# A change to a kernel

A Trainium2 kernel in raw Bass. Each change is traced through the code before it is run; then its result is given, and at the end why.

## The inputs

From the reference program:

~~~python
kernel_name = 'mk_gnn_preln_d2_gnn_r32_da72ae'
_drawn_inputs = setup_inputs
def setup_inputs(seed: int=0):
    np.random.seed(seed)
    _w = jnp.asarray
    def _rec_inputs():
        import jax
        import jax.numpy as jnp
        _gk = jax.random.key(seed)
        x = -0.0002928 + 1 * jax.random.normal(jax.random.fold_in(_gk, 1), (256, 512), jnp.float32)
        src = jax.random.randint(jax.random.fold_in(_gk, 2), (8192,), 0, 256, jnp.int32)
        dst = jax.random.randint(jax.random.fold_in(_gk, 3), (8192,), 0, 256, jnp.int32)
        _o = jnp.argsort(dst, stable=True)
        src = src[_o]
        dst = dst[_o]
        return (x, src, dst)
    x, src, dst = _rec_inputs()
    def _L0_gnn_setup():
        import jax, jax.numpy as jnp
        import numpy as np
        N = 256
        D = 512
        E = 8192
        STEPS = 3
        key = jax.random.key(seed)
        k1, k2, k3 = jax.random.split(key, 3)
        x = jax.random.normal(k1, (N, D), dtype=jnp.float32)
        edge_index = jax.random.randint(k2, (2, E), 0, N, dtype=jnp.int32)
        W = jax.random.normal(k3, (D, D), dtype=jnp.float32) / np.sqrt(D)
        b = jnp.zeros((D,), dtype=jnp.float32)
        diffusion_weights = jnp.ones((STEPS + 1,), dtype=jnp.float32) / (STEPS + 1)
        return {'x': x, 'edge_index': edge_index, 'W': W, 'b': b, 'diffusion_weights': diffusion_weights}
    _L0_gnn_all = _L0_gnn_setup()
    _L0_gnn_in = {k: v for k, v in _L0_gnn_all.items() if k in ('W', 'b', 'diffusion_weights')}
    del _L0_gnn_all
    def _L1_gnn_setup():
        import jax, jax.numpy as jnp
        import numpy as np
        NUM_NODES = 256
        NUM_EDGES = 8192
        IN_C = 512
        OUT_C = 512
        key = jax.random.key(seed)
        k1, k2, k3, k4 = jax.random.split(key, 4)
        x = jax.random.normal(k1, (NUM_NODES, IN_C), dtype=jnp.float32)
        edge_index = jax.random.randint(k2, (2, NUM_EDGES), 0, NUM_NODES, dtype=jnp.int64)
        W = jax.random.normal(k3, (OUT_C, IN_C), dtype=jnp.float32) * (1.0 / np.sqrt(IN_C))
        b = jax.random.normal(k4, (OUT_C,), dtype=jnp.float32) * 0.01
        return {'x': x, 'edge_index': edge_index, 'W': W, 'b': b}
    _L1_gnn_all = _L1_gnn_setup()
    _L1_gnn_in = {k: v for k, v in _L1_gnn_all.items() if k in ('W', 'b')}
    del _L1_gnn_all
    return {'x': x, 'src': src, 'dst': dst, 'L0_gnn_W': _L0_gnn_in['W'], 'L0_gnn_b': _L0_gnn_in['b'], 'L0_gnn_diffusion_weights': _L0_gnn_in['diffusion_weights'], 'L1_gnn_W': _L1_gnn_in['W'], 'L1_gnn_b': _L1_gnn_in['b']}
def setup_inputs(seed=0):
    import zlib
    import numpy as np
    out = dict(_drawn_inputs(seed))
    spreads = {'L0_gnn_b': (0.0, 0.1), 'L0_gnn_diffusion_weights': (0.25, 0.6)}
    factors = {'L1_gnn_b': 6.683}
    for name, (base, spread) in spreads.items():
        noise = np.random.default_rng([zlib.crc32(name.encode()), seed]).standard_normal(out[name].shape)
        drawn = base * np.exp(spread * noise) if base else spread * noise
        out[name] = jnp.asarray(drawn.astype(out[name].dtype))
    for name, factor in factors.items():
        out[name] = (out[name] * factor).astype(out[name].dtype)
    return out
~~~

## The kernel

This version passes the check below. Parts that the changes do not touch are left out, as marked.

~~~python
from contextlib import ExitStack
import concourse.bass as bass
from concourse import mybir
F32 = mybir.dt.float32
BF16 = mybir.dt.bfloat16
FP16 = mybir.dt.float16
FP8 = mybir.dt.float8e5
I32 = mybir.dt.int32
U16 = mybir.dt.uint16
ALU = mybir.AluOpType
ACT = mybir.ActivationFunctionType
P = 128
EPS = 1e-5
def gnn_kernel(nc: bass.Bass, x, src, dst, w0, b0, dw, w1, b1, out):
    N, D = x.shape
    E = src.shape[0]
    NB = N // P
    DB = D // P
    CH = E // P
    BATCH = 8
    NBATCH = CH // BATCH
    GROUP_OF = [0, 0, 0, 1, 1, 1, 2, 2]
    NG = GROUP_OF[-1] + 1
    FOLD = 4096.0
    ONE8, FOLD8 = 60.0, 108.0
    ROUND = 1.5 * 2.0 ** 23 * FOLD
# ... lines 27 to 35 stand in the diff
    with ExitStack() as ctx:
        def sb(name, shape, dt):
            return ctx.enter_context(nc.sbuf_tensor(name, shape, dt))
        def sem(name):
            return ctx.enter_context(nc.semaphore(name))
        bank = [ctx.enter_context(nc.psum_tensor(f"bank{i}", [P, 512], F32)) for i in range(8)]
        count_ps = [bank[0], bank[1], bank[0]]
        h0T_ps = [bank[2], bank[3]]
        h_ps = [bank[4], bank[5]]
# ... lines 45 to 47 left out
        small_ps = bank[3]
        z0_ps = bank[2]
        z1_ps = [bank[0], bank[1]]
        w1T_ps = [bank[2], bank[3]]
# ... lines 52 to 54 left out
        x_sb = sb("x_sb", [P, NB, D], F32)
        w0_sb = sb("w0_sb", [P, DB, D], F32)
        w1_sb = sb("w1_sb", [P, DB, D], F32)
        b0_row = sb("b0_row", [P, D], F32)
        b1_row = sb("b1_row", [P, D], F32)
        dw_sb = sb("dw_sb", [P, 4], F32)
        iota_lo = sb("iota_lo", [P, SB], U16)
        iota_hi = sb("iota_hi", [P, SA, 2], U16)
        ident = sb("ident", [P, P], F32)
        ident_bf = sb("ident_bf", [P, P], BF16)
        eye = sb("eye", [P, NB, N], BF16)
        ones = sb("ones", [P, 1], BF16)
        eps = sb("eps", [P, 1], F32)
        field = sb("field", [P, 4, CH, 2], U16)
        parity = sb("parity", [P, 2, CH, 2], U16)
        upper = sb("upper", [P, CH, 2], BF16)
        byte_s = sb("byte_s", [P, CH, 2], BF16)
        shift_d = sb("shift_d", [P, CH, 2], BF16)
        byte_d = sb("byte_d", [P, CH, 2], BF16)
        hi_s = sb("hi_s", [P, CH, SA, 2], BF16)
        lo_s = sb("lo_s", [P, CH, SB], BF16)
        lov_s = sb("lov_s", [P, CH, SB], BF16)
        hi_d = sb("hi_d", [P, CH, TA, 2], BF16)
        lo_d = sb("lo_d", [P, CH, TB], BF16)
        lov_d = sb("lov_d", [P, CH, TB], BF16)
        hot_s = sb("hot_s", [P, CH, N // 2], U16)
        hot_d = sb("hot_d", [P, CH, P // 2], U16)
        rounded = sb("rounded", [P, NG, N], F32)
        low = sb("low", [P, N], BF16)
# ... lines 84 to 100 stand in the diff
        poly = sb("poly", [P, NB, N], F32)
        deg = sb("deg", [P, NB], F32)
        droot = sb("droot", [P, NB], F32)
        dinv = sb("dinv", [P, NB], F32)
        dpart = sb("dpart", [P, 3, NB], BF16)
# ... lines 106 to 130 stand in the diff
        rest = sb("rest", [P, NB, D], F32)
        o_sb = sb("o_sb", [P, NB, D], F32)
        src_in, dst_in, dw_in, b0_in, b1_in = (sem(n) for n in ("src_in", "dst_in", "dw_in", "b0_in", "b1_in"))
        x_in = [sem(f"x_in{m}") for m in range(NB)]
        w0_in = [sem(f"w0_in{k}") for k in range(2)]
        w1_in = sem("w1_in")
        iota_ok, ident_ok, eye_ok, const_ok = (sem(n) for n in ("iota_ok", "ident_ok", "eye_ok", "const_ok"))
        zero_ok, identb_ok = sem("zero_ok"), sem("identb_ok")
        own_low, own_high = sem("own_low"), sem("own_high")
        fields_ok, bytes_ok, halves_ok, lov_ok = (sem(n) for n in ("fields_ok", "bytes_ok", "halves_ok", "lov_ok"))
# ... lines 141 to 159 stand in the diff
        def _(sp):
            sp.dma_start(idx[:, 0, :], src.rearrange("(p c) -> p c", p=P)).then_inc(src_in, 16)
            for m in range(NB):
                sp.dma_start(x_sb[:, m, :], x[m * P:(m + 1) * P, :]).then_inc(x_in[m], 16)
# ... lines 164 to 166 left out
            sp.dma_start(b0_row[:], b0.rearrange("(a d) -> a d", a=1).broadcast_to([P, D])).then_inc(b0_in, 16)
            sp.dma_start(w1_sb[:], w1.rearrange("(k p) n -> p k n", p=P)).then_inc(w1_in, 16)
            sp.dma_start(b1_row[:], b1.rearrange("(a d) -> a d", a=1).broadcast_to([P, D])).then_inc(b1_in, 16)
            for m in range(NB):
                for c in range(2):
                    sp.wait_ge(o_ok, 2 * m + c + 1)
                    sp.dma_start(out[m * P:(m + 1) * P, c * HALF:(c + 1) * HALF],
                                 o_sb[:, m, c * HALF:(c + 1) * HALF]).then_inc(stored, 16)
            sp.wait_ge(stored, 16 * 2 * NB)
        @block.gpsimd
        def _(pool):
# ... lines 178 to 183 left out
            pool.iota(iota_hi[:], [[1, SA], [0, 2]], base=0, channel_multiplier=0,
                      allow_small_or_imprecise_dtypes=True).then_inc(iota_ok, 1)
            pool.memset(ident[:], 0.0).then_inc(zero_ok, 1)
            pool.memset(eye[:], 0.0).then_inc(zero_ok, 1)
            pool.memset(ones[:], 1.0).then_inc(const_ok, 1)
            pool.memset(eps[:], EPS).then_inc(const_ok, 1)
            pool.wait_ge(zero_ok, 3)
            pool.affine_select(ident[:], ident[:], pattern=[[1, P]], compare_op=ALU.not_equal, fill=1.0,
# ... lines 192 to 197 stand in the diff
            act.dma_start(dw_sb[:], dw.rearrange("(a d) -> a d", a=1).broadcast_to([P, 4])).then_inc(dw_in, 16)
            act.preload_act_table(ACT.Sqrt)
# ... lines 200 to 254 stand in the diff
                act.activation(gT[:, c], g_ps[c][:, 0:N], ACT.Copy).then_inc(gT_act, 1)
            take_w1(3)
            for m in range(NB):
                act.activation(x1[:, m], u[:, m], ACT.Copy, scale=einv[:, m:m + 1]).then_inc(x1_ok, 1)
        @block.vector
        def _(dve):
            halves = idx[:].bitcast(U16).rearrange("p s (c t) -> p s c t", t=2)
            def low_half(s):
                return halves[:, s, :, 0:1].broadcast_to([P, CH, 2])
# ... lines 264 to 274 stand in the diff
            dve.tensor_scalar(parity[:, 0], low_half(0), 1, None, ALU.bitwise_and)
            field_of(0, 0, 5, SA - 1)
            field_of(1, 0, 1, SB - 1)
            dve.wait_ge(dst_in, 16)
            dve.tensor_scalar(parity[:, 1], low_half(1), 1, None, ALU.bitwise_and).then_inc(parity_ok, 1)
            field_of(2, 1, 4, TA - 1)
            field_of(3, 1, 1, TB - 1)
            dve.tensor_scalar(upper[:], low_half(1), float(P), FOLD8 - ONE8, ALU.is_ge, ALU.mult).then_inc(fields_ok, 1)
# ... lines 283 to 305 stand in the diff
                i0 = hi[:, c].rearrange("p c a (n t) -> p c a n t", n=1).broadcast_to([P, BATCH, na, nb // 2, 2])
# ... lines 307 to 313 stand in the diff
                dve.wait_ge(rounded_ok, g + 1)
                v = count_ps[g][:, 0:N]
                if g == 0:
                    dve.tensor_scalar(flags[:, g, 1], v, FOLD, None, ALU.is_ge)
                    dve.scalar_tensor_tensor(flags[:, g, 0], rounded[:, g], ROUND, v, ALU.subtract,
                                             ALU.not_equal).then_inc(decoded, 1)
                    return
                dve.wait_ge(decoded, g)
                dve.scalar_tensor_tensor(low[:], rounded[:, g], ROUND, v, ALU.subtract,
                                         ALU.not_equal).then_inc(low_ok, 1)
# ... lines 324 to 371 stand in the diff
                                         accum_out=rowsum[:, m:m + 1]).then_inc(adj_ok, 1)
            dve.wait_ge(adj_ok, NB)
            dve.tensor_scalar(deg256[:], rowsum[:], 1.0, 1.0 / SCALE, ALU.max, ALU.mult).then_inc(deg256_ok, 1)
# ... lines 375 to 395 stand in the diff
                dve.scalar_tensor_tensor(em[:, 1, m], m2_ps[m][:, 0:N], einv[:, m:m + 1], em[:, 0, m], ALU.mult,
                                         ALU.subtract).then_inc(emlo_ok, 1)
            dve.wait_ge(dws_ok, 1)
            for m in range(NB):
# ... lines 400 to 487 stand in the diff
                                         ALU.add).then_inc(rest_ok, 1)
            for m in range(NB):
                dve.wait_ge(rest_ok, m + 1)
                for c in range(2):
                    cols = slice(c * HALF, (c + 1) * HALF)
                    dve.wait_ge(o_done, 2 * m + c + 1)
                    dve.scalar_tensor_tensor(o_sb[:, m, cols], o_ps[m][c][:, 0:HALF], dout[:, m:m + 1], rest[:, m, cols],
                                             ALU.mult, ALU.add).then_inc(o_ok, 1)
        @block.tensor
        def _(pe):
            def cols(m):
                return slice(m * P, (m + 1) * P)
# ... lines 500 to 502 left out
            for _ in range(WARMUP):
                pe.matmul(sym_ps[0][:, 0:P], ident_bf[:], ident_bf[:], start=True, stop=True)
            def turn_h0(m):
                pe.wait_ge(h0_ok, m + 1)
                for k in range(DB):
                    last = pe.transpose(h0T_ps[m][:, cols(k)], h0[:, m, cols(k)], ident[:])
                last.then_inc(h0T_done, 1)
# ... lines 510 to 520 stand in the diff
            def times_w0(m, k):
                if k == 0:
                    pe.wait_ge(h0T_ok, m + 1)
                pe.wait_ge(w0_in[k // 2], 16)
                mm = pe.matmul(h_ps[m][:, :], h0T[:, m, k], w0_sb[:, k], start=(k == 0), stop=(k == DB - 1))
                if k == DB - 1:
                    mm.then_inc(hw_done, 1)
            def count(b):
                g = GROUP_OF[b]
                first, final = b == GROUP_OF.index(g), b == NBATCH - 1 - GROUP_OF[::-1].index(g)
                pe.wait_ge(hot_ok, b + 1)
                if first and g >= 2:
                    pe.wait_ge(decoded, g - 1)
                for c in range(b * BATCH, (b + 1) * BATCH):
                    mm = pe.matmul(count_ps[g][:, 0:N], hot_d8[:, c, :], hot_s8[:, c, :],
# ... lines 536 to 550 stand in the diff
                for k in range(NB):
                    last = pe.matmul(sym_ps[m][:, cols(k)], of[:, k, cols(m)], ident_bf[:],
                                     start=False, stop=(final and k == NB - 1))
                return last
            pe.wait_ge(decoded, NG - 1)
            for m in range(NB):
                add_both(m, prior, True, False)
            times_w0(1, 0)
            pe.wait_ge(own_low, 1)
            pe.wait_ge(own_high, 1)
            for m in range(NB):
                add_both(m, own[:], False, True).then_inc(sym_done, 1)
            times_w0(1, 1)
            pe.wait_ge(adj_ok, NB)
# ... lines 565 to 571 stand in the diff
            times_w0(1, 2)
            for m in range(NB):
                for k in range(NB):
                    pe.wait_ge(emhi_ok, k + 1)
                    pe.matmul(m3_ps[m][:, 0:N], adj[:, k, cols(m)], em[:, 0, k], start=(k == 0), stop=False)
                    pe.wait_ge(emlo_ok, k + 1)
                    mm = pe.matmul(m3_ps[m][:, 0:N], adj[:, k, cols(m)], em[:, 1, k], start=False, stop=(k == NB - 1))
                mm.then_inc(m3_done, 1)
# ... lines 580 to 585 stand in the diff
            mm.then_inc(deg_done, 1)
            for k in range(NB):
                pe.wait_ge(poly_ok, k + 1)
                pe.wait_ge(hw_ok, k + 1)
                mm = pe.matmul(z0_ps[:, :], poly[:, k, cols(0)], hw[:, k], start=(k == 0), stop=(k == NB - 1))
            mm.then_inc(z_done, 1)
            for c in range(2):
                for k in range(NB):
                    mm = pe.matmul(z1_ps[c][:, 0:HALF], poly[:, k, cols(1)], hw[:, k, c * HALF:(c + 1) * HALF],
                                   start=(k == 0), stop=(k == NB - 1))
                mm.then_inc(z_done, 1)
# ... lines 597 to 605 stand in the diff
                    for part, ready in ((0, h1hi_ok), (1, h1lo_ok)):
                        if c % 2 == 0:
                            pe.wait_ge(ready, 2 * k + c // 2 + 1)
                        mm = pe.matmul(g_ps[c][:, 0:N], h1[:, part, k, cols(c)], loop[:, k],
# ... lines 610 to 619 stand in the diff
                mm = pe.matmul(o_ps[m][c][:, 0:HALF], gT[:, k, cols(m)], w1T[:, k, c * HALF:(c + 1) * HALF],
                               start=(k == 0), stop=(k == DB - 1))
                if k == DB - 1:
                    mm.then_inc(o_done, 1)
            for k in range(DB):
                pe.wait_ge((gT_act, gT_dve)[k % 2], k // 2 + 1)
                pe.wait_ge(w1T_ok, k + 1)
# ... lines 627 to 647 left out
~~~

## The check

Each version is built for the chip and then run in the instruction-level simulator with its race detector on. The run must end, and the outputs must be finite and agree with the reference within bounds. A version can fail by a data race, a semaphore race, a deadlock, NaN or inf, wrong values, a read of memory that it has not written, or a refusal by the build. The simulator fills memory that was never written with NaN and refuses most reads of bytes that still belong to an earlier tile.

## Change 1, to the kernel above

~~~diff
--- before.py
+++ after.py
@@ -27,9 +27,8 @@
     assert NB == 2 and len(GROUP_OF) == NBATCH
     assert max(GROUP_OF.count(g) for g in range(NG)) * BATCH * P < FOLD
     assert GROUP_OF.count(NG - 1) * BATCH * P <= FOLD / 2
-    PARTS = 2
     HALF = D // 2
-    WARMUP = 60
+    WARMUP = 50
     SCALE = 256.0
     SA, SB = 8, 16
     TA, TB = 8, 8
@@ -84,17 +83,22 @@
         flags = sb("flags", [P, NG - 1, NB, N], BF16)
         prior = flags[:, NG - 2]
         own = sb("own", [P, NB, N], BF16)
-        prior_loop = sb("prior_loop", [P, NB, N], BF16)
+        prior_eye = sb("prior_eye", [P, NB, N], BF16)
+        total = sb("total", [P, NB, N], BF16)
+        absent = sb("absent", [P, NB, N], BF16)
         loop = sb("loop", [P, NB, N], BF16)
         adj = sb("adj", [P, NB, N], BF16)
         rowsum = sb("rowsum", [P, NB], F32)
         deg256 = sb("deg256", [P, NB], F32)
         e256 = sb("e256", [P, NB], F32)
+        e_hi = sb("e_hi", [P, NB], FP16)
+        e_lo = sb("e_lo", [P, NB], F32)
         einv = sb("einv", [P, NB], F32)
         ea = sb("ea", [P, 2, NB, N], FP16)
         em = sb("em", [P, 2, NB, N], FP16)
         w0deg = sb("w0deg", [P, NB], F32)
         dws = sb("dws", [P, 2], F32)
+        eye_w0 = sb("eye_w0", [P, NB, N], F32)
         adj_w1 = sb("adj_w1", [P, NB, N], F32)
         poly_a = sb("poly_a", [P, NB, N], F32)
         poly_b = sb("poly_b", [P, NB, N], F32)
@@ -106,25 +110,27 @@
         drest = sb("drest", [P, 2, NB], F32)
         rowsq = sb("rowsq", [P, NB], F32)
         dscale = sb("dscale", [P, NB], F32)
+        dscaled = sb("dscaled", [P, NB], F32)
         dbias = sb("dbias", [P, NB], F32)
         igain = sb("igain", [P, NB], F32)
         dout = sb("dout", [P, NB], F32)
-        bsum = sb("bsum", [P, NB], F32)
         beta = sb("beta", [P, NB], F32)
-        stat0_sb = sb("stat0_sb", [P, NB, 6], F32)
-        stat1_sb = sb("stat1_sb", [P, NB, 2, 6], F32)
-        mv = sb("mv", [P, 2, NB, 2], F32)
+        scratch = sb("scratch", [P, 5, D], F32)
+        negmean = sb("negmean", [P, 2, NB], F32)
+        sumsq = sb("sumsq", [P, 2, NB], F32)
         std = sb("std", [P, NB], F32)
         rstd = sb("rstd", [P, NB], F32)
+        usum = sb("usum", [P, 1], F32)
+        stat1_sb = sb("stat1_sb", [P, 2, 6], F32)
+        mv = sb("mv", [P, 2], F32)
         gain = sb("gain", [P, NB], F32)
-        shift = sb("shift", [P, 2, NB], F32)
         h0 = sb("h0", [P, NB, D], F32)
         h0T = sb("h0T", [P, NB, DB, P], F32)
         w1T = sb("w1T", [P, DB, D], F32)
         hw = sb("hw", [P, NB, D], F32)
         xd = sb("xd", [P, NB, D], F32)
         u = sb("u", [P, NB, D], F32)
-        y = sb("y", [P, NB, D], F32)
+        centred = sb("centred", [P, NB, D], F32)
         h1 = sb("h1", [P, 2, NB, D], FP16)
         gT = sb("gT", [P, DB, N], F32)
         x1 = sb("x1", [P, NB, D], F32)
@@ -141,19 +147,24 @@
         parity_ok, act_bytes = sem("parity_ok"), sem("act_bytes")
         hot_ok = sem("hot_ok")
         counted, rounded_ok, decoded, low_ok = (sem(n) for n in ("counted", "rounded_ok", "decoded", "low_ok"))
-        stat0, mv0, std0, rstd0, shift0, h0_ok = (sem(n) for n in ("stat0", "mv0", "std0", "rstd0", "shift0", "h0_ok"))
+        negmean0, sumsq0, std0, rstd0, h0_ok = (sem(n) for n in ("negmean0", "sumsq0", "std0", "rstd0", "h0_ok"))
         h0T_done, h0T_ok, w1T_done, w1T_ok = (sem(n) for n in ("h0T_done", "h0T_ok", "w1T_done", "w1T_ok"))
         hw_done, hw_ok = sem("hw_done"), sem("hw_ok")
-        sym_done, adj_ok, loop_ok, deg256_ok, e256_ok = (sem(n) for n in ("sym_done", "adj_ok", "loop_ok", "deg256_ok", "e256_ok"))
+        sym_done, adj_ok, deg256_ok, e256_ok, ehi_ok, elo_ok = (
+            sem(n) for n in ("sym_done", "adj_ok", "deg256_ok", "e256_ok", "ehi_ok", "elo_ok"))
+        eahi_act = sem("eahi_act")
+        prior_eye_ok, total_ok, absent_ok, loop_ok = (
+            sem(n) for n in ("prior_eye_ok", "total_ok", "absent_ok", "loop_ok"))
         eahi_ok, ealo_ok, einv_ok, m2_done, emhi_ok, emlo_ok, m3_done = (
             sem(n) for n in ("eahi_ok", "ealo_ok", "einv_ok", "m2_done", "emhi_ok", "emlo_ok", "m3_done"))
-        adjw_ok, polya_ok, polyb_ok, poly_ok, w0deg_ok, dws_ok, xd_ok = (
-            sem(n) for n in ("adjw_ok", "polya_ok", "polyb_ok", "poly_ok", "w0deg_ok", "dws_ok", "xd_ok"))
-        deg_done, deg_ok, droot_ok, dinv_ok, dpart_ok, beta_done, beta_ok, dscale_ok, rowsq_ok = (
-            sem(n) for n in ("deg_done", "deg_ok", "droot_ok", "dinv_ok", "dpart_ok", "beta_done", "beta_ok", "dscale_ok", "rowsq_ok"))
-        z_done, u_ok, stat1, mv1, igain_ok, gain_ok, shift1 = (
-            sem(n) for n in ("z_done", "u_ok", "stat1", "mv1", "igain_ok", "gain_ok", "shift1"))
-        y_ok, h1hi_ok, h1lo_ok, g_done, gT_act, gT_dve = (sem(n) for n in ("y_ok", "h1hi_ok", "h1lo_ok", "g_done", "gT_act", "gT_dve"))
+        eyew_ok, adjw_ok, polya_ok, polyb_ok, poly_ok, w0deg_ok, dws_ok, xd_ok = (
+            sem(n) for n in ("eyew_ok", "adjw_ok", "polya_ok", "polyb_ok", "poly_ok", "w0deg_ok", "dws_ok", "xd_ok"))
+        deg_done, deg_ok, droot_ok, dinv_ok, dpart_ok, beta_done, beta_ok, dscale_ok, rowsq_ok, dbias_ok, dout_ok = (
+            sem(n) for n in ("deg_done", "deg_ok", "droot_ok", "dinv_ok", "dpart_ok", "beta_done", "beta_ok",
+                             "dscale_ok", "rowsq_ok", "dbias_ok", "dout_ok"))
+        z_done, u_ok, negmean1, sumsq1, stat1, mv1, igain_ok, gain_ok = (
+            sem(n) for n in ("z_done", "u_ok", "negmean1", "sumsq1", "stat1", "mv1", "igain_ok", "gain_ok"))
+        centred_ok, h1hi_ok, h1lo_ok, g_done, gT_act, gT_dve = (sem(n) for n in ("centred_ok", "h1hi_ok", "h1lo_ok", "g_done", "gT_act", "gT_dve"))
         x1_ok, rest_ok, o_done, o_ok, stored = (sem(n) for n in ("x1_ok", "rest_ok", "o_done", "o_ok", "stored"))
         block = ctx.enter_context(nc.Block())
         @block.sync
@@ -192,6 +203,35 @@
                                base=0, channel_multiplier=-1).then_inc(ident_ok, 1)
             pool.affine_select(eye[:], eye[:], pattern=[[-P, NB], [1, N]], compare_op=ALU.not_equal, fill=1.0,
                                base=0, channel_multiplier=-1).then_inc(eye_ok, 1)
+            pool.wait_ge(eye_ok, 1)
+            pool.wait_ge(decoded, NG - 1)
+            pool.tensor_tensor(prior_eye[:], prior, eye[:], ALU.add).then_inc(prior_eye_ok, 1)
+            pool.wait_ge(prior_eye_ok, 1)
+            pool.wait_ge(own_low, 1)
+            pool.wait_ge(own_high, 1)
+            pool.tensor_tensor(total[:], own[:], prior_eye[:], ALU.add).then_inc(total_ok, 1)
+            for m in range(NB):
+                pool.wait_ge(eyew_ok, m + 1)
+                pool.wait_ge(adjw_ok, m + 1)
+                pool.tensor_tensor(poly_a[:, m], eye_w0[:, m], adj_w1[:, m], ALU.add).then_inc(polya_ok, 1)
+            pool.tensor_tensor(rowsq[:], rowsum[:], rowsum[:], ALU.mult).then_inc(rowsq_ok, 1)
+            pool.wait_ge(deg_ok, 1)
+            pool.tensor_scalar(dscale[:], deg[:], SCALE ** -2, None, ALU.mult).then_inc(dscale_ok, 1)
+            pool.wait_ge(rowsq_ok, 1)
+            pool.wait_ge(dscale_ok, 1)
+            pool.tensor_scalar(dscaled[:], dscale[:], 1.0 / D, None, ALU.mult)
+            pool.tensor_tensor(dbias[:], rowsq[:], dscale[:], ALU.mult).then_inc(dbias_ok, 1)
+            pool.wait_ge(dbias_ok, 1)
+            pool.tensor_scalar(dbias[:], dbias[:], EPS, None, ALU.mult).then_inc(dbias_ok, 1)
+            pool.wait_ge(dinv_ok, 1)
+            pool.tensor_copy(dpart[:, 0], dinv[:]).then_inc(dpart_ok, 1)
+            pool.tensor_scalar(dout[:], dinv[:], 1.0 / SCALE, None, ALU.mult).then_inc(dout_ok, 1)
+            pool.wait_ge(dpart_ok, 1)
+            pool.tensor_tensor(drest[:, 0], dinv[:], dpart[:, 0], ALU.subtract).then_inc(dpart_ok, 1)
+            pool.wait_ge(dpart_ok, 2)
+            pool.tensor_copy(dpart[:, 1], drest[:, 0]).then_inc(dpart_ok, 1)
+            pool.wait_ge(dpart_ok, 3)
+            pool.tensor_tensor(dpart[:, 2], drest[:, 0], dpart[:, 1], ALU.subtract).then_inc(dpart_ok, 1)
         @block.scalar
         def _(act):
             act.dma_start(idx[:, 1, :], dst.rearrange("(p c) -> p c", p=P)).then_inc(dst_in, 16)
@@ -200,55 +240,82 @@
             act.wait_ge(parity_ok, 1)
             act.activation(shift_d[:], parity[:, 1], ACT.Copy, scale=255.0, bias=1.0).then_inc(act_bytes, 1)
             act.activation(byte_s[:], parity[:, 0], ACT.Copy, scale=255.0 * ONE8, bias=ONE8).then_inc(act_bytes, 1)
-            act.wait_ge(const_ok, 2)
-            for m in range(NB):
-                act.wait_ge(mv0, m + 1)
-                act.activation(std[:, m:m + 1], mv[:, 0, m, 1:2], ACT.Sqrt, bias=eps[:, 0:1]).then_inc(std0, 1)
-            for m in range(NB):
-                act.wait_ge(shift0, m + 1)
-                act.activation(h0[:, m], x_sb[:, m], ACT.Relu, scale=rstd[:, m:m + 1],
-                               bias=shift[:, 0, m:m + 1]).then_inc(h0_ok, 1)
-            for m in range(NB):
+            def centre0(m):
+                act.wait_ge(x_in[m], 16)
+                act.activation(scratch[:, m], x_sb[:, m], ACT.Copy, scale=-1.0 / D,
+                               accum_out=negmean[:, 0, m:m + 1]).then_inc(negmean0, 1)
+                act.wait_ge(negmean0, m + 1)
+                act.activation(h0[:, m], x_sb[:, m], ACT.Relu, bias=negmean[:, 0, m:m + 1]).then_inc(h0_ok, 1)
+            def deviation0(m):
+                act.activation(scratch[:, NB + m], x_sb[:, m], ACT.Square, bias=negmean[:, 0, m:m + 1],
+                               accum_out=sumsq[:, 0, m:m + 1]).then_inc(sumsq0, 1)
+            def take_h0(m):
                 act.wait_ge(h0T_done, m + 1)
                 act.activation(h0T[:, m].rearrange("p k n -> p (k n)"), h0T_ps[m][:, :], ACT.Copy).then_inc(h0T_ok, 1)
+            centre0(0)
+            take_h0(0)
+            centre0(1)
+            take_h0(1)
+            for m in range(NB):
+                deviation0(m)
+            act.wait_ge(sumsq0, NB)
+            act.wait_ge(const_ok, 2)
+            act.activation(std[:], sumsq[:, 0], ACT.Sqrt, scale=1.0 / D, bias=eps[:, 0:1]).then_inc(std0, 1)
             for g in range(NG - 1):
                 act.wait_ge(counted, g + 1)
                 act.activation(rounded[:, g], count_ps[g][:, 0:N], ACT.Copy, bias=ROUND).then_inc(rounded_ok, 1)
             act.wait_ge(rounded_ok, NG)
             act.activation(own[:, 1], rounded[:, NG - 1], ACT.Copy, bias=-ROUND).then_inc(own_high, 1)
             act.wait_ge(dw_in, 16)
-            for m in range(NB):
-                act.wait_ge(adj_ok, m + 1)
-                act.activation(adj_w1[:, m], adj[:, m], ACT.Copy, scale=dw_sb[:, 1:2]).then_inc(adjw_ok, 1)
+            act.wait_ge(adj_ok, 1)
+            act.activation(adj_w1[:, 0], adj[:, 0], ACT.Copy, scale=dw_sb[:, 1:2]).then_inc(adjw_ok, 1)
+            act.wait_ge(adj_ok, NB)
+            act.activation(w0deg[:], rowsum[:], ACT.Copy, scale=dw_sb[:, 0:1]).then_inc(w0deg_ok, 1)
+            act.wait_ge(e256_ok, 1)
+            act.activation(ea[:, 0, 1], adj[:, 1], ACT.Copy, scale=e256[:, 1:2]).then_inc(eahi_act, 1)
+            act.wait_ge(w0deg_ok, 1)
+            act.activation(eye_w0[:, 0], eye[:, 0], ACT.Copy, scale=w0deg[:, 0:1]).then_inc(eyew_ok, 1)
+            act.activation(adj_w1[:, 1], adj[:, 1], ACT.Copy, scale=dw_sb[:, 1:2]).then_inc(adjw_ok, 1)
+            act.activation(eye_w0[:, 1], eye[:, 1], ACT.Copy, scale=w0deg[:, 1:2]).then_inc(eyew_ok, 1)
             for m in range(NB):
                 act.wait_ge(m2_done, m + 1)
                 act.wait_ge(einv_ok, 1)
                 act.activation(em[:, 0, m], m2_ps[m][:, 0:N], ACT.Copy, scale=einv[:, m:m + 1]).then_inc(emhi_ok, 1)
-            for m in range(NB):
-                act.activation(xd[:, m], x_sb[:, m], ACT.Copy, scale=rowsum[:, m:m + 1]).then_inc(xd_ok, 1)
+            act.wait_ge(total_ok, 1)
+            act.activation(absent[:], total[:], ACT.Relu, scale=-1.0, bias=1.0).then_inc(absent_ok, 1)
+            act.wait_ge(absent_ok, 1)
+            act.activation(loop[:], absent[:], ACT.Copy, scale=-1.0, bias=1.0).then_inc(loop_ok, 1)
             act.wait_ge(deg_ok, 1)
             act.activation(droot[:], deg[:], ACT.Sqrt).then_inc(droot_ok, 1)
-            def root(m):
-                act.wait_ge(mv1, m + 1)
-                act.wait_ge(dscale_ok, 2)
-                act.activation(igain[:, m:m + 1], mv[:, 1, m, 1:2], ACT.Sqrt, scale=dscale[:, m:m + 1],
-                               bias=dbias[:, m:m + 1]).then_inc(igain_ok, 1)
+            for m in range(NB):
+                act.activation(xd[:, m], x_sb[:, m], ACT.Copy, scale=rowsum[:, m:m + 1]).then_inc(xd_ok, 1)
             def value(m, c):
                 half = slice(c * HALF, (c + 1) * HALF)
-                act.wait_ge(shift1, m + 1)
-                act.activation(h1[:, 0, m, half], u[:, m, half], ACT.Relu, scale=gain[:, m:m + 1],
-                               bias=shift[:, 1, m:m + 1]).then_inc(h1hi_ok, 1)
+                act.wait_ge(gain_ok, m + 1)
+                act.wait_ge(centred_ok, 2 * m + c + 1)
+                act.activation(h1[:, 0, m, half], centred[:, m, half], ACT.Copy,
+                               scale=gain[:, m:m + 1]).then_inc(h1hi_ok, 1)
             def take_w1(k):
                 act.wait_ge(w1T_done, k + 1)
                 act.activation(w1T[:, k], w1T_ps[k % 2][:, :], ACT.Copy).then_inc(w1T_ok, 1)
-            root(0)
+            take_w1(0)
+            take_w1(1)
+            act.wait_ge(u_ok, 1)
+            act.activation(negmean[:, 1, 0:1], usum[:], ACT.Copy, scale=-1.0 / D).then_inc(negmean1, 1)
+            act.wait_ge(negmean1, 1)
+            act.activation(scratch[:, 2 * NB], u[:, 0], ACT.Square, bias=negmean[:, 1, 0:1],
+                           accum_out=sumsq[:, 1, 0:1]).then_inc(sumsq1, 1)
+            act.wait_ge(dbias_ok, 2)
+            act.wait_ge(sumsq1, 1)
+            act.activation(igain[:, 0:1], sumsq[:, 1, 0:1], ACT.Sqrt, scale=dscaled[:, 0:1],
+                           bias=dbias[:, 0:1]).then_inc(igain_ok, 1)
             value(0, 0)
             value(0, 1)
-            take_w1(0)
-            root(1)
+            act.wait_ge(mv1, 1)
+            act.activation(igain[:, 1:2], mv[:, 1:2], ACT.Sqrt, scale=dscale[:, 1:2],
+                           bias=dbias[:, 1:2]).then_inc(igain_ok, 1)
             value(1, 0)
             value(1, 1)
-            take_w1(1)
             take_w1(2)
             for c in (0, 2):
                 act.wait_ge(g_done, c + 1)
@@ -264,11 +331,10 @@
             def field_of(f, s, shift_by, mask):
                 return dve.tensor_scalar(field[:, f], low_half(s), shift_by, mask,
                                          ALU.logical_shift_right, ALU.bitwise_and)
-            CP = CH // PARTS
             def paired(ap, n):
-                return ap.rearrange("p c (a t) -> p c a t", a=1).broadcast_to([P, CP, n, 2])
+                return ap.rearrange("p c (a t) -> p c a t", a=1).broadcast_to([P, CH, n, 2])
             def shared(ap, n):
-                return ap.rearrange("p (c n) t -> p c n t", c=1).broadcast_to([P, CP, n, 2])
+                return ap.rearrange("p (c n) t -> p c n t", c=1).broadcast_to([P, CH, n, 2])
             def in_pairs(ap):
                 return ap.rearrange("p c (n t) -> p c n t", t=2)
             dve.wait_ge(src_in, 16)
@@ -283,23 +349,20 @@
             dve.wait_ge(fields_ok, 1)
             dve.wait_ge(iota_ok, 2)
             lo_table = iota_lo[:].rearrange("p (n t) -> p n t", t=2)
-            def prepare(part):
-                c = slice(part * CP, (part + 1) * CP)
-                dve.tensor_tensor(in_pairs(lo_d[:, c]), shared(lo_table[:, 0:TB // 2], TB // 2),
-                                  paired(field[:, 3, c], TB // 2), ALU.is_equal)
-                dve.tensor_tensor(in_pairs(lo_s[:, c]), shared(lo_table, SB // 2),
-                                  paired(field[:, 1, c], SB // 2), ALU.is_equal).then_inc(halves_ok, 1)
-                if part == 0:
-                    dve.wait_ge(act_bytes, 1)
-                    dve.scalar_tensor_tensor(byte_d[:], upper[:], ONE8, shift_d[:], ALU.add, ALU.mult).then_inc(bytes_ok, 1)
-                dve.tensor_tensor(hi_d[:, c], shared(iota_hi[:], TA), paired(field[:, 2, c], TA), ALU.is_equal)
-                dve.tensor_tensor(hi_s[:, c], shared(iota_hi[:], SA), paired(field[:, 0, c], SA), ALU.is_equal)
-                dve.wait_ge(halves_ok, part + 1)
-                dve.wait_ge(bytes_ok, 1)
-                dve.tensor_tensor(in_pairs(lov_d[:, c]), in_pairs(lo_d[:, c]), paired(byte_d[:, c], TB // 2), ALU.mult)
-                dve.wait_ge(act_bytes, 2)
-                dve.tensor_tensor(in_pairs(lov_s[:, c]), in_pairs(lo_s[:, c]), paired(byte_s[:, c], SB // 2),
-                                  ALU.mult).then_inc(lov_ok, 1)
+            dve.tensor_tensor(in_pairs(lo_d[:]), shared(lo_table[:, 0:TB // 2], TB // 2),
+                              paired(field[:, 3], TB // 2), ALU.is_equal)
+            dve.tensor_tensor(in_pairs(lo_s[:]), shared(lo_table, SB // 2),
+                              paired(field[:, 1], SB // 2), ALU.is_equal).then_inc(halves_ok, 1)
+            dve.wait_ge(act_bytes, 1)
+            dve.scalar_tensor_tensor(byte_d[:], upper[:], ONE8, shift_d[:], ALU.add, ALU.mult).then_inc(bytes_ok, 1)
+            dve.tensor_tensor(hi_d[:], shared(iota_hi[:], TA), paired(field[:, 2], TA), ALU.is_equal)
+            dve.tensor_tensor(hi_s[:], shared(iota_hi[:], SA), paired(field[:, 0], SA), ALU.is_equal)
+            dve.wait_ge(halves_ok, 1)
+            dve.wait_ge(bytes_ok, 1)
+            dve.tensor_tensor(in_pairs(lov_d[:]), in_pairs(lo_d[:]), paired(byte_d[:], TB // 2), ALU.mult)
+            dve.wait_ge(act_bytes, 2)
+            dve.tensor_tensor(in_pairs(lov_s[:]), in_pairs(lo_s[:]), paired(byte_s[:], SB // 2),
+                              ALU.mult).then_inc(lov_ok, 1)
             def expand(hot, hi, lov, na, nb, b):
                 c = slice(b * BATCH, (b + 1) * BATCH)
                 o = hot[:, c].rearrange("p c (a n t) -> p c a n t", a=na, t=2)
@@ -307,7 +370,6 @@
                 i1 = lov[:, c].rearrange("p c (a n t) -> p c a n t", a=1, t=2).broadcast_to([P, BATCH, na, nb // 2, 2])
                 return dve.tensor_tensor(o, i0, i1, ALU.mult)
             def batch(b):
-                dve.wait_ge(lov_ok, b * BATCH // CP + 1)
                 expand(hot_d, hi_d, lov_d, TA, TB, b)
                 expand(hot_s, hi_s, lov_s, SA, SB, b).then_inc(hot_ok, 1)
             def decode(g):
@@ -324,48 +386,27 @@
                 dve.scalar_tensor_tensor(flags[:, g, 1], v, FOLD, flags[:, g - 1, 1], ALU.is_ge, ALU.max)
                 dve.wait_ge(low_ok, g)
                 dve.tensor_tensor(flags[:, g, 0], low[:], flags[:, g - 1, 0], ALU.max).then_inc(decoded, 1)
-            def norm_stats0(m):
-                dve.wait_ge(x_in[m], 16)
-                dve.bn_stats(stat0_sb[:, m], x_sb[:, m]).then_inc(stat0, 1)
-            def norm_mean0(m):
-                dve.wait_ge(stat0, m + 1)
-                dve.bn_aggr(mv[:, 0, m], stat0_sb[:, m]).then_inc(mv0, 1)
-            prepare(0)
-            batch(0)
-            norm_stats0(0)
-            norm_stats0(1)
-            norm_mean0(0)
-            norm_mean0(1)
-            batch(1)
-            dve.wait_ge(std0, NB)
-            dve.reciprocal(rstd[:], std[:]).then_inc(rstd0, 1)
-            dve.wait_ge(rstd0, 1)
-            for m in range(NB):
-                dve.scalar_tensor_tensor(shift[:, 0, m:m + 1], mv[:, 0, m, 0:1], -1.0, rstd[:, m:m + 1],
-                                         ALU.mult, ALU.mult).then_inc(shift0, 1)
-            batch(2)
-            batch(3)
-            prepare(1)
             def take_hw(m):
-                if m == 0:
-                    dve.wait_ge(b0_in, 16)
+                dve.wait_ge(b0_in, 16)
+                dve.wait_ge(rstd0, 1)
                 dve.wait_ge(hw_done, m + 1)
-                dve.tensor_tensor(hw[:, m], h_ps[m][:, :], b0_row[:], ALU.add).then_inc(hw_ok, 1)
-            for b in range(4, NBATCH - 1):
+                dve.scalar_tensor_tensor(hw[:, m], h_ps[m][:, :], rstd[:, m:m + 1], b0_row[:], ALU.mult,
+                                         ALU.add).then_inc(hw_ok, 1)
+            dve.wait_ge(lov_ok, 1)
+            for b in range(5):
                 batch(b)
             decode(0)
-            batch(NBATCH - 1)
+            for b in range(5, NBATCH):
+                batch(b)
             decode(1)
-            dve.wait_ge(eye_ok, 1)
-            dve.wait_ge(decoded, NG - 1)
-            dve.tensor_tensor(prior_loop[:], prior, eye[:], ALU.max)
-            take_hw(0)
             v = count_ps[NG - 1][:, 0:N]
             dve.wait_ge(counted, NG)
             dve.tensor_scalar(rounded[:, NG - 1], v, ROUND, None, ALU.add).then_inc(rounded_ok, 1)
             dve.wait_ge(rounded_ok, NG)
             dve.scalar_tensor_tensor(own[:, 0], rounded[:, NG - 1], ROUND, v, ALU.subtract,
                                      ALU.not_equal).then_inc(own_low, 1)
+            dve.wait_ge(std0, 1)
+            dve.reciprocal(rstd[:], std[:]).then_inc(rstd0, 1)
             for m in range(NB):
                 dve.wait_ge(sym_done, m + 1)
                 dve.scalar_tensor_tensor(adj[:, m], sym_ps[m][:, 0:N], 1.0, eye[:, m], ALU.min, ALU.add,
@@ -375,21 +416,17 @@
             dve.wait_ge(deg256_ok, 1)
             dve.reciprocal(e256[:], deg256[:]).then_inc(e256_ok, 1)
             dve.wait_ge(e256_ok, 1)
-            for m in range(NB):
-                dve.tensor_scalar(ea[:, 0, m], adj[:, m], e256[:, m:m + 1], None, ALU.mult).then_inc(eahi_ok, 1)
-            for m in range(NB):
-                dve.wait_ge(eahi_ok, m + 1)
-                dve.scalar_tensor_tensor(ea[:, 1, m], adj[:, m], e256[:, m:m + 1], ea[:, 0, m], ALU.mult,
-                                         ALU.subtract).then_inc(ealo_ok, 1)
+            dve.tensor_copy(e_hi[:], e256[:]).then_inc(ehi_ok, 1)
+            dve.tensor_scalar(ea[:, 0, 0], adj[:, 0], e256[:, 0:1], None, ALU.mult).then_inc(eahi_ok, 1)
+            dve.wait_ge(ehi_ok, 1)
+            dve.tensor_tensor(e_lo[:], e256[:], e_hi[:], ALU.subtract).then_inc(elo_ok, 1)
+            dve.wait_ge(elo_ok, 1)
+            for m in range(NB):
+                dve.tensor_scalar(ea[:, 1, m], adj[:, m], e_lo[:, m:m + 1], None, ALU.mult).then_inc(ealo_ok, 1)
             dve.tensor_scalar(einv[:], e256[:], 1.0 / SCALE, None, ALU.mult).then_inc(einv_ok, 1)
             dve.wait_ge(dw_in, 16)
-            dve.tensor_scalar(w0deg[:], rowsum[:], dw_sb[:, 0:1], None, ALU.mult).then_inc(w0deg_ok, 1)
             dve.tensor_scalar(dws[:], dw_sb[:, 2:4], 1.0 / SCALE, None, ALU.mult).then_inc(dws_ok, 1)
-            dve.wait_ge(w0deg_ok, 1)
-            for m in range(NB):
-                dve.wait_ge(adjw_ok, m + 1)
-                dve.scalar_tensor_tensor(poly_a[:, m], eye[:, m], w0deg[:, m:m + 1], adj_w1[:, m], ALU.mult,
-                                         ALU.add).then_inc(polya_ok, 1)
+            take_hw(0)
             for m in range(NB):
                 dve.wait_ge(emhi_ok, m + 1)
                 dve.wait_ge(einv_ok, 1)
@@ -400,88 +437,65 @@
                 dve.wait_ge(polya_ok, m + 1)
                 dve.scalar_tensor_tensor(poly_b[:, m], m2_ps[m][:, 0:N], dws[:, 0:1], poly_a[:, m], ALU.mult,
                                          ALU.add).then_inc(polyb_ok, 1)
-            dve.wait_ge(own_high, 1)
-            dve.scalar_tensor_tensor(loop[:], own[:], 1.0, prior_loop[:], ALU.min, ALU.max).then_inc(loop_ok, 1)
+            dve.wait_ge(deg_done, 1)
+            dve.tensor_scalar(deg[:], small_ps[:, 0:NB], 1e-30, None, ALU.max).then_inc(deg_ok, 1)
             for m in range(NB):
                 dve.wait_ge(m3_done, m + 1)
                 dve.wait_ge(polyb_ok, m + 1)
                 dve.scalar_tensor_tensor(poly[:, m], m3_ps[m][:, 0:N], dws[:, 1:2], poly_b[:, m], ALU.mult,
                                          ALU.add).then_inc(poly_ok, 1)
             take_hw(1)
-            dve.wait_ge(deg_done, 1)
-            dve.tensor_scalar(deg[:], small_ps[:, 0:NB], 1e-30, None, ALU.max).then_inc(deg_ok, 1)
-            dve.tensor_tensor(rowsq[:], rowsum[:], rowsum[:], ALU.mult).then_inc(rowsq_ok, 1)
-            dve.wait_ge(deg_ok, 1)
-            dve.tensor_scalar(dscale[:], deg[:], SCALE ** -2, None, ALU.mult).then_inc(dscale_ok, 1)
             dve.wait_ge(droot_ok, 1)
             dve.reciprocal(dinv[:], droot[:]).then_inc(dinv_ok, 1)
-            dve.wait_ge(dinv_ok, 1)
-            dve.tensor_copy(dpart[:, 0], dinv[:]).then_inc(dpart_ok, 1)
-            dve.wait_ge(rowsq_ok, 1)
-            dve.wait_ge(dscale_ok, 1)
-            dve.scalar_tensor_tensor(dbias[:], rowsq[:], EPS, dscale[:], ALU.mult, ALU.mult).then_inc(dscale_ok, 1)
-            dve.wait_ge(dpart_ok, 1)
-            dve.tensor_tensor(drest[:, 0], dinv[:], dpart[:, 0], ALU.subtract).then_inc(dpart_ok, 1)
-            dve.tensor_scalar(dout[:], dinv[:], 1.0 / SCALE, None, ALU.mult)
-            dve.wait_ge(dpart_ok, 2)
-            dve.tensor_copy(dpart[:, 1], drest[:, 0]).then_inc(dpart_ok, 1)
-            dve.wait_ge(dpart_ok, 3)
-            dve.tensor_tensor(dpart[:, 2], drest[:, 0], dpart[:, 1], ALU.subtract).then_inc(dpart_ok, 1)
-            def join(part, m, cols, z):
-                dve.wait_ge(z_done, part + 1)
-                dve.wait_ge(xd_ok, m + 1)
-                dve.scalar_tensor_tensor(u[:, m, cols], z, 0.0, xd[:, m, cols], ALU.max, ALU.add).then_inc(u_ok, 1)
-            def norm_stats1(part, m, c, cols):
-                dve.wait_ge(u_ok, part + 1)
-                dve.bn_stats(stat1_sb[:, m, c], u[:, m, cols]).then_inc(stat1, 1)
             def norm_gain1(m):
                 dve.wait_ge(igain_ok, m + 1)
                 dve.reciprocal(gain[:, m:m + 1], igain[:, m:m + 1]).then_inc(gain_ok, 1)
-                dve.wait_ge(gain_ok, m + 1)
-                dve.scalar_tensor_tensor(shift[:, 1, m:m + 1], mv[:, 1, m, 0:1], -1.0, gain[:, m:m + 1],
-                                         ALU.mult, ALU.mult).then_inc(shift1, 1)
-            def whole(m, c):
+            def centre(m, c, mean, op):
                 cols = slice(c * HALF, (c + 1) * HALF)
-                dve.wait_ge(shift1, m + 1)
-                dve.tensor_scalar(y[:, m, cols], u[:, m, cols], gain[:, m:m + 1], shift[:, 1, m:m + 1], ALU.mult,
-                                  ALU.add).then_inc(y_ok, 1)
+                dve.tensor_scalar(centred[:, m, cols], u[:, m, cols], mean, 0.0, op, ALU.max).then_inc(centred_ok, 1)
             def remainder(m, c):
                 cols = slice(c * HALF, (c + 1) * HALF)
-                dve.wait_ge(y_ok, 2 * m + c + 1)
+                dve.wait_ge(gain_ok, m + 1)
+                dve.wait_ge(centred_ok, 2 * m + c + 1)
                 dve.wait_ge(h1hi_ok, 2 * m + c + 1)
-                dve.scalar_tensor_tensor(h1[:, 1, m, cols], y[:, m, cols], 0.0, h1[:, 0, m, cols], ALU.max,
-                                         ALU.subtract).then_inc(h1lo_ok, 1)
-            first, second, both = slice(0, HALF), slice(HALF, D), slice(0, D)
-            join(0, 0, both, z0_ps[:, :])
-            norm_stats1(0, 0, 0, both)
-            dve.wait_ge(stat1, 1)
-            dve.bn_aggr(mv[:, 1, 0], stat1_sb[:, 0, 0]).then_inc(mv1, 1)
-            join(1, 1, first, z1_ps[0][:, 0:HALF])
+                dve.scalar_tensor_tensor(h1[:, 1, m, cols], centred[:, m, cols], gain[:, m:m + 1], h1[:, 0, m, cols],
+                                         ALU.mult, ALU.subtract).then_inc(h1lo_ok, 1)
+            dve.wait_ge(z_done, 1)
+            dve.wait_ge(xd_ok, 1)
+            dve.scalar_tensor_tensor(u[:, 0], z0_ps[:, :], 0.0, xd[:, 0], ALU.max, ALU.add,
+                                     accum_out=usum[:]).then_inc(u_ok, 1)
+            dve.wait_ge(xd_ok, 2)
+            def join(c):
+                cols = slice(c * HALF, (c + 1) * HALF)
+                dve.wait_ge(z_done, c + 2)
+                dve.scalar_tensor_tensor(u[:, 1, cols], z1_ps[c][:, 0:HALF], 0.0, xd[:, 1, cols], ALU.max,
+                                         ALU.add).then_inc(u_ok, 1)
+                dve.wait_ge(u_ok, c + 2)
+                dve.bn_stats(stat1_sb[:, c], u[:, 1, cols]).then_inc(stat1, 1)
+            dve.wait_ge(negmean1, 1)
+            centre(0, 0, negmean[:, 1, 0:1], ALU.add)
+            join(0)
+            centre(0, 1, negmean[:, 1, 0:1], ALU.add)
             norm_gain1(0)
-            norm_stats1(1, 1, 0, first)
-            whole(0, 0)
-            whole(0, 1)
-            join(2, 1, second, z1_ps[1][:, 0:HALF])
-            norm_stats1(2, 1, 1, second)
-            dve.wait_ge(stat1, 3)
-            dve.bn_aggr(mv[:, 1, 1], stat1_sb[:, 1]).then_inc(mv1, 1)
+            join(1)
+            dve.wait_ge(stat1, 2)
+            dve.bn_aggr(mv[:], stat1_sb[:]).then_inc(mv1, 1)
             remainder(0, 0)
+            dve.wait_ge(mv1, 1)
+            centre(1, 0, mv[:, 0:1], ALU.subtract)
             norm_gain1(1)
-            whole(1, 0)
-            whole(1, 1)
+            centre(1, 1, mv[:, 0:1], ALU.subtract)
             remainder(0, 1)
             remainder(1, 0)
             remainder(1, 1)
-            dve.wait_ge(beta_done, 1)
-            sums = small_ps[:, 16:16 + 3 * NB].rearrange("p (m t) -> p m t", t=3)
-            dve.tensor_reduce(bsum[:], sums, mybir.AxisListType.X, ALU.add).then_inc(beta_ok, 1)
             for c in (1, 3):
                 dve.wait_ge(g_done, c + 1)
                 dve.tensor_copy(gT[:, c], g_ps[c][:, 0:N]).then_inc(gT_dve, 1)
+            dve.wait_ge(beta_done, 1)
+            dve.tensor_tensor(beta[:], small_ps[:, 16:16 + NB], dinv[:], ALU.mult).then_inc(beta_ok, 1)
+            dve.wait_ge(b1_in, 16)
             dve.wait_ge(beta_ok, 1)
-            dve.tensor_tensor(beta[:], bsum[:], dinv[:], ALU.mult).then_inc(beta_ok, 1)
-            dve.wait_ge(b1_in, 16)
-            dve.wait_ge(beta_ok, 2)
+            dve.wait_ge(dout_ok, 1)
             for m in range(NB):
                 dve.wait_ge(x1_ok, m + 1)
                 dve.scalar_tensor_tensor(rest[:, m], b1_row[:], beta[:, m:m + 1], x1[:, m], ALU.mult,
@@ -510,11 +524,13 @@
             def turn_w1(k):
                 if k == 0:
                     pe.wait_ge(w1_in, 16)
+                    pe.wait_ge(h0T_ok, 1)
+                elif k == 1:
+                    pe.wait_ge(h0T_ok, 2)
+                elif k == 2:
                     pe.wait_ge(u_ok, 1)
-                elif k == 1:
+                else:
                     pe.wait_ge(beta_ok, 1)
-                else:
-                    pe.wait_ge(w1T_ok, k - 1)
                 for o in range(DB):
                     last = pe.transpose(w1T_ps[k % 2][:, cols(o)], w1_sb[:, o, cols(k)], ident[:])
                 last.then_inc(w1T_done, 1)
@@ -536,15 +552,22 @@
                                    start=(first and c == b * BATCH), stop=(final and c == (b + 1) * BATCH - 1))
                 if final:
                     mm.then_inc(counted, 1)
+            pe.wait_ge(ident_ok, 1)
+            turn_h0(0)
+            times_w0(0, 0)
+            turn_h0(1)
+            times_w0(0, 1)
             count(0)
             count(1)
-            pe.wait_ge(ident_ok, 1)
-            turn_h0(0)
-            turn_h0(1)
-            for b in range(2, 6):
-                count(b)
-                times_w0(0, b - 2)
+            times_w0(0, 2)
+            count(2)
+            count(3)
+            times_w0(0, 3)
+            count(4)
+            count(5)
+            turn_w1(0)
             count(6)
+            turn_w1(1)
             count(7)
             def add_both(m, of, first, final):
                 pe.matmul(sym_ps[m][:, 0:N], ident_bf[:], of[:, m], start=first, stop=False)
@@ -565,7 +588,10 @@
             for m in range(NB):
                 for part, ready in ((0, eahi_ok), (1, ealo_ok)):
                     for k in range(NB):
-                        pe.wait_ge(ready, k + 1)
+                        if part == 0 and k == 1:
+                            pe.wait_ge(eahi_act, 1)
+                        else:
+                            pe.wait_ge(ready, k + 1)
                         mm = pe.matmul(m2_ps[m][:, 0:N], adj[:, k, cols(m)], ea[:, part, k],
                                        start=(part == 0 and k == 0), stop=(part == 1 and k == NB - 1))
                 mm.then_inc(m2_done, 1)
@@ -580,6 +606,7 @@
             times_w0(1, 3)
             pe.wait_ge(loop_ok, 1)
             pe.wait_ge(const_ok, 1)
+            pe.wait_ge(w1T_ok, 2)
             for m in range(NB):
                 for k in range(NB):
                     mm = pe.matmul(small_ps[:, m:m + 1], loop[:, k, cols(m)], ones[:], start=(k == 0), stop=(k == NB - 1))
@@ -597,9 +624,10 @@
                 if c == 0:
                     pe.wait_ge(dpart_ok, 4)
                     for m in range(NB):
-                        for k in range(NB):
-                            mm = pe.matmul(small_ps[:, 16 + 3 * m:19 + 3 * m], loop[:, k, cols(m)],
-                                           dpart[:, :, k], start=(k == 0), stop=(k == NB - 1))
+                        for t in range(3):
+                            for k in range(NB):
+                                mm = pe.matmul(small_ps[:, 16 + m:17 + m], loop[:, k, cols(m)], dpart[:, t, k:k + 1],
+                                               start=(t == 0 and k == 0), stop=(t == 2 and k == NB - 1))
                     mm.then_inc(beta_done, 1)
             def gather(k):
                 for c in range(DB):
@@ -610,10 +638,8 @@
                                        start=(k == 0 and part == 0), stop=(k == NB - 1 and part == 1))
                     if k == NB - 1:
                         mm.then_inc(g_done, 1)
-            turn_w1(0)
-            turn_w1(1)
+            turn_w1(2)
             gather(0)
-            turn_w1(2)
             gather(1)
             turn_w1(3)
             def times_w1(m, k, c):
~~~

### Trace

1. Hunks in order.
 - Constants: PARTS goes, WARMUP becomes 50.
 - Buffers: prior_eye, total, absent, e_hi, e_lo, eye_w0, dscaled, scratch, negmean, sumsq, usum and centred come in. prior_loop, bsum, stat0_sb, shift and y go.
 - Semaphores: negmean0, sumsq0, eahi_act, total_ok, absent_ok, eyew_ok, dbias_ok, dout_ok, centred_ok and others.
 - Pool: prior_eye, total, poly_a, rowsq, dscale, dscaled, dbias, dpart and dout.
 - Scalar: layer-0 centring, std, ea[:, 0, 1], w0deg, eye_w0, absent/loop, the deg root, take_w1(0) and take_w1(1) after xd, layer-1 statistics.
 - Vector: halves prepared once, rstd folded into hw, deg moved before poly, u/centred/remainder.
 - Tensor: turn_w1(0) and turn_w1(1) move into the counting phase on bank[2] and bank[3]; a `w1T_ok` wait is added before the degree matmuls; beta is accumulated in one column per m.

2. Layer-0 chain. `centre0(0)` waits x_in[0], writes negmean[:, 0, 0] and raises negmean0 to 1. The Relu waits `negmean0, m + 1`, then raises h0_ok to 1. The Tensor queue's turn_h0(0) waits h0_ok 1, fills bank[2] and raises h0T_done to 1; take_h0(0) reads it and raises h0T_ok to 1. For m=1 the numbers are 2, 2, 2 and 2 on bank[3]. Dropping rstd from h0 is compensated by `rstd[:, m:m + 1]` in take_hw, since a positive scale passes through Relu and the product. std waits `sumsq0, NB` and const_ok 2. No value or order fault shows here.

3. Does the early w1 transpose overwrite bank[2] while h0T is read? turn_w1(0) waits `h0T_ok, 1`, raised by the only reader of bank[2]; turn_w1(1) waits `h0T_ok, 2` for bank[3]. w1T_done then reaches 2. Both banks are protected, and they stay occupied until take_w1(0) and take_w1(1) copy them out.

4. Counting. Groups are batches 0-2, 3-5 and 6-7. Batch 6 is the first of g=2, which reuses bank[0], and `pe.wait_ge(decoded, g - 1)` asks decoded 1. The Vector queue issues decode(0) after batch 4, and counted 1 needs only batches 0-2. rounded_ok 1 comes from the Scalar queue after std, which needs only inputs and const_ok. That part advances. decode(1) needs counted 2, from batch 5, and rounded_ok 2.

5. Split of e256. For m=0, ea hi = adj * e256 rounded to FP16, and ea lo = adj * (e256 - e_hi). adj is min(sym, 1) + eye, so its values are 0, 1 and 2, and scaling by 1 or 2 commutes with the rounding in this range. The Scalar write of ea[:, 0, 1] waits e256_ok 1 and raises eahi_act; the PE waits eahi_act for k=1 and eahi_ok 1 for k=0. Consistent.

6. Pool operands. Everything listed is in SBUF: prior, eye, own, rowsum, deg, dinv. The Trainium skill's PSUM page bars GpSimd from PSUM; none of these touches it. rowsum is read after eyew_ok 2, which lies behind `act.wait_ge(adj_ok, NB)`. total waits prior_eye_ok, own_low and own_high. loop = 1 - relu(1 - total) gives 0 or 1 as before. The accesses are legal and ordered.

7. Progress to the degree phase. sym_done goes to 2 and adj_ok to 2. The Scalar queue runs adj_w1[0], w0deg, ea, eye_w0 and em, then `total_ok`, absent and loop, raising loop_ok to 1. m2, m3 and times_w0(1, 3) can proceed on the PE, whose waits in m3 are emhi_ok and emlo_ok. Before em lo the Vector queue needs take_hw(0), so hw_done 1, given by times_w0(0, 3) far earlier. Its poly_b needs polya_ok from Pool, which needs only eyew_ok and adjw_ok. All of that arrives.

8. Question: who frees bank[2] and bank[3] before the degree matmuls? The PE now issues, in order:
 `pe.wait_ge(loop_ok, 1)`, `pe.wait_ge(const_ok, 1)`, `pe.wait_ge(w1T_ok, 2)`, then the small_ps matmuls on bank[3], then `mm.then_inc(deg_done, 1)`.
 w1T_ok is raised only in take_w1, on the Scalar queue. Value 2 needs take_w1(0) and take_w1(1).

9. The Scalar queue after loop_ok reads, in order: `act.wait_ge(deg_ok, 1)`, the Sqrt of deg, two xd activations, the definitions of value and take_w1, then `take_w1(0)` and `take_w1(1)`. The `def` lines issue nothing; both calls stand after the deg_ok wait.
 deg_ok is raised by one line only, on the Vector queue: `dve.wait_ge(deg_done, 1)` followed by `dve.tensor_scalar(deg[:], small_ps[:, 0:NB], ...).then_inc(deg_ok, 1)`.

10. Values at that point: PE holds at w1T_ok >= 2 with w1T_ok = 0. Scalar holds at deg_ok >= 1 with deg_ok = 0. Vector holds at deg_done >= 1 with deg_done = 0. Pool, past rowsq, holds at deg_ok >= 1. SP holds at o_ok. The cycle is w1T_ok -> deg_ok -> deg_done -> w1T_ok. Is some other copy of w1T in unseen text? The Scalar body is wholly printed from the dw_in DMA to the end, and the Vector body is printed too. The omitted ranges of the other queues precede the warm-up, sit among the loads, or follow the last w1T_ok waits on the PE itself, which is already stopped. No printed increment breaks the cycle. In the earlier version turn_w1(0) waited u_ok 1, after the degree work, so this wait did not exist.

11. Remaining places, briefly. beta uses one column, 16+m, with start only at t=0, k=0, and the groups for m=0 and m=1 run one after the other; the sum is the same. dscaled has no increment of its own; its reader waits dbias_ok 2, raised by later Pool instructions on the same partitions of the same cores. Bank names for sym, m2, m3 and g are in omitted lines, so nothing is claimed about them.

12. Weighing: the three-engine cycle in steps 8 to 10 depends on no timing and is met on every schedule, before z0, layer 1 or any store. Nothing in the earlier phases shows a race, a bad value or an illegal operand. The forecast is a deadlock at the degree matmuls.

Verdict before the run: it deadlocks (chance of passing: 2 in 100).

### Result

The version failed with a data race.

~~~text
RaceCondition: Single-core race (core 0)
READ(eye) without proper synchronization with prior op WRITE(eye) which is Pool instruction #15, but this READ is only synchronized with Pool instructions through #14.
Prior Instruction I-86 :  PL TensorScalarAffineSelect out=[dt.bfloat16@eye_set:[[512, 128], [1, 512]]] in=[R[Pool_val_1065353216_87], dt.bfloat16@eye_set:[[512, 128], [1, 512]]] base=0 pattern=[[-128, 2], [1, 256]] channel_multiplier=-1 compare_op=AluOpType.not_equal fill_value=nan  update:S[eye_ok]++1
Current Instruction I-268 : DVE TensorScalarPtr wait:S[sym_done]>=1 out=[dt.bfloat16@adj_set:[[512, 128], [1, 256]], dt.float32@rowsum_set:[[2, 128], [1, 1]]] in=[dt.float32@bank6_set:[[512, 128], [1, 256]], 1, dt.bfloat16@eye_set:[[512, 128], [1, 256]]] op0=AluOpType.min reverse0=False op1=AluOpType.add reverse1=False apply_transpose=False is_tensor_scalar_addr=False is_scalar_tensor_tensor=True is_tensor_tensor_scan=False negate_second_output=False  update:S[adj_ok]++1
~~~

## Trying a fix

The message sets the first Vector write of `adj`, which waits only for `sym_done` 1, against Pool instruction 15, the `affine_select` that fills `eye` and raises `eye_ok`. The Vector queue is ordered through Pool 14 only. The change deleted `dve.wait_ge(eye_ok, 1)` along with `prior_loop`; nothing leading to `sym_done` replaces it, since Pool's own wait orders only `prior_eye`. The wait is owed before the `adj` loop; Scalar's `eye_w0` reads then inherit it through `adj_ok`. Steps 8 to 10 also hold: PE needs `w1T_ok` 2 before raising `deg_done`, while both raising calls stand behind `act.wait_ge(deg_ok, 1)`. Those copies must precede that wait. Dropping the PE wait instead would let `small_ps` overwrite bank[3] before its copy.

~~~diff
--- before.py
+++ after.py
@@ -286,4 +286,9 @@
             act.wait_ge(absent_ok, 1)
             act.activation(loop[:], absent[:], ACT.Copy, scale=-1.0, bias=1.0).then_inc(loop_ok, 1)
+            def take_w1(k):
+                act.wait_ge(w1T_done, k + 1)
+                act.activation(w1T[:, k], w1T_ps[k % 2][:, :], ACT.Copy).then_inc(w1T_ok, 1)
+            take_w1(0)
+            take_w1(1)
             act.wait_ge(deg_ok, 1)
             act.activation(droot[:], deg[:], ACT.Sqrt).then_inc(droot_ok, 1)
@@ -296,9 +301,4 @@
                 act.activation(h1[:, 0, m, half], centred[:, m, half], ACT.Copy,
                                scale=gain[:, m:m + 1]).then_inc(h1hi_ok, 1)
-            def take_w1(k):
-                act.wait_ge(w1T_done, k + 1)
-                act.activation(w1T[:, k], w1T_ps[k % 2][:, :], ACT.Copy).then_inc(w1T_ok, 1)
-            take_w1(0)
-            take_w1(1)
             act.wait_ge(u_ok, 1)
             act.activation(negmean[:, 1, 0:1], usum[:], ACT.Copy, scale=-1.0 / D).then_inc(negmean1, 1)
@@ -408,4 +408,5 @@
             dve.wait_ge(std0, 1)
             dve.reciprocal(rstd[:], std[:]).then_inc(rstd0, 1)
+            dve.wait_ge(eye_ok, 1)
             for m in range(NB):
                 dve.wait_ge(sym_done, m + 1)
~~~

`eye_ok` comes from Pool before any Pool wait on counting results, so the restored wait cannot close a cycle. `w1T_done` 2 follows batch 6 on the PE and needs only `w1_in`, `h0T_ok` and earlier counting, so both copies can run before the degree matmuls and free bank[2] and bank[3]. The remaining risk is a later fault hidden by the early stop, or a left-out bank name: `m2_ps` or `m3_ps` on those banks would clash. The recounted later waits all advance. Chance of passing: 85 in 100.

The patched version passed the check.

The run confirms that both edits together pass; no run tested either alone, so the deadlock repair is not proven by itself, and the version was not run on a chip. The patch cures both faults. It gives up the `xd` activations standing ahead of the copies, which could also stand before `act.wait_ge(total_ok, 1)`. "needs only" in the forecast is false: the PE also passes `pe.wait_ge(w0_in[k // 2], 16)` first.

## Why change 1 failed

A read needs an ordering path from the latest write of its bytes; the rule comes from the message. Before the change, the wait ahead of the `prior_loop` instruction gave the later Vector reads that path.

The Trainium skill's architecture page calls unsynchronised access by two engines a real hazard. Pool issues the write early, but on a chip nothing printed guarantees that it lands before the read (not run).

The trace in hindsight. Step 1 listed `prior_loop` as gone without listing the waits that left with it. Step 7 then passed "adj_ok to 2" without asking who writes `eye` before the `adj` instruction reads it. Step 6 checked the operands of Pool's instructions, which are ordered, and so could not cover a read on the Vector queue. Three more statements are false, though none hid the race. Step 4 says that `std` "needs only inputs and const_ok" and that counted 1 "needs only batches 0-2": the Scalar queue first passes the `h0T_done` waits of `take_h0`, and the PE first passes `turn_h0` and the `w0_in` waits of `times_w0`. Step 7 says that polya_ok "needs only eyew_ok and adjw_ok": Pool first passes its waits on `decoded`, `own_low` and `own_high`. All of these waits advance. Step 12 nevertheless claimed no race in the earlier phases. Searching the printed lines of the changed code for `eye_ok` waits finds only Pool's.

The cycle in steps 8 to 10 holds by the printed code, but the run stopped at the earlier race, so the deadlock itself was not run. The patched version does not have it. Step 12 ranked a later fault first.

To carry over. When a change deletes an instruction together with the wait before it, check every later use of the buffer the wait guarded, on that queue and on the queues that were ordered through it, and follow each remaining wait back to the exact producer instruction it covers.
